# A change to a kernel

A Trainium2 kernel in raw Bass. Each change is traced through the code before it is run; then its result is given, and at the end why.

## The kernel

This version passes the check below. Parts that the changes do not touch are left out, as marked.

~~~python
import itertools
from contextlib import ExitStack
import concourse.bass as bass
import concourse.mybir as mybir
import numpy as np
F32 = mybir.dt.float32
F32R = mybir.dt.float32r
ALU = mybir.AluOpType
ACT = mybir.ActivationFunctionType
AX = mybir.AxisListType
P = 128
D = 512
NF = D // P
HEADS, HD = 16, 32
GROUPS = HEADS // 4
DFF = 2048
NM = DFF // P
TOK = 512
NB = TOK // P
SUP = 1024
CH = 32
NC = SUP // CH
NU = GROUPS * NC
TC = TOK // CH
TU = GROUPS * TC
# ... lines 26 to 29 left out
SHORT = {"allow_slow_non_contiguous": True}
# ... lines 31 to 44 left out
class Lane:
    def __init__(self, sem):
        self.sem, self.count, self.work, self.waited = sem, 0, [], {}
    def do(self, issue, *waits):
        self.wait(*waits)
        self.count += 1
        self.work.append(("do", issue, None))
        return self.sem, self.count
    def wait(self, *waits):
        for w in waits:
# ... lines 55 to 60 left out
            if self.waited.get(id(sem), 0) < value:
                self.waited[id(sem)] = value
                self.work.append(("wait", sem, value))
    def dma(self, box, out, src, *waits, **kw):
        self.wait(*waits)
        box.count += 16
        self.work.append(("dma", (out, src, kw), box.sem))
        return box.sem, box.count
    def run(self, eng):
        for kind, what, arg in self.work:
            if kind == "wait":
                eng.wait_ge(what, arg)
            elif kind == "do":
                what(eng).then_inc(self.sem, 1)
            else:
                out, src, kw = what
                eng.dma_start(out, src, **kw).then_inc(arg, 16)
# ... lines 78 to 80 left out
def macaron(nc, a, consts, out, x1_d, z_d, heads_d, beta_d, lt_d):
    T = a["L0_attn_x"].shape[1]
    NT, NS = T // TOK, T // SUP
    x_v = a["L0_attn_x"].rearrange("a (t b p) d -> (a t) p b d", b=NB, p=P)
    out_v = out.rearrange("a (t b p) d -> (a t) p b d", b=NB, p=P)
    x1_v = x1_d.rearrange("(t b p) d -> t p b d", b=NB, p=P)
    z_v = z_d.rearrange("(t b p) d -> t p b d", b=NB, p=P)
    top = ExitStack()
    with top:
        def sem(name):
            return top.enter_context(nc.semaphore(name))
        def box(name):
            return Box(sem(name))
        pe, act, dve, pool, sp = (Lane(sem(f"s_{n}")) for n in ("pe", "act", "dve", "pool", "sp"))
        lanes = (pe, act, dve, pool, sp)
        def sbuf(stack, name, shape, dt=F32):
            return stack.enter_context(nc.sbuf_tensor(name, shape, dt))
        bank = [top.enter_context(nc.psum_tensor(f"bank{i}", [P, 512], F32)) for i in range(8)]
        bank_read = [None] * 8
        cst = sbuf(top, "cst", [P, C_END])
        win = sbuf(top, "win", [P, NF, P])
        wout = sbuf(top, "wout", [P, D])
# ... lines 103 to 107 left out
        boutb = sbuf(top, "boutb", [P, D])
# ... lines 109 to 118 left out
        loads = [(cst[:, :], consts), (boutb[:, :], row(a["L0_ffn_bout"], D))]
        for h in range(2):
            r = slice(64 * h, 64 * h + 64)
            loads += [(win[:, :, r], a["L0_ffn_Win"].rearrange("(k p) m -> p k m", p=P)),
                      (wout[r, :], a["L0_ffn_Wout"]),
                      (w1t[r, :], W1[:, 8 * h:8 * h + 8]), (b1t[r, :], B1[:, 8 * h:8 * h + 8]),
                      (w2t[r, :], W2[:, 8 * h:8 * h + 8]), (bint[r, :], col(a["L0_ffn_bin_"]))]
        loads.append((b2t[0:64, :], col(a["L0_ffn_b2"])))
        for o, s in loads:
            par = sp.dma(d_par, o, s, zb2)
        half_w = act.do(lambda e: e.activation(wout[:, :], wout[:, :], ACT.Copy, scale=0.5), par)
        half_b = act.do(lambda e: e.activation(boutb[:, :], boutb[:, :], ACT.Copy, scale=0.5), par)
        fold = dve.do(lambda e: e.scalar_tensor_tensor(b1t[:, :], w1t[:, :], bint[:, 0:1], b1t[:, :],
                                                       ALU.mult, ALU.add), par)
        ready = [par, half_w, half_b, fold]
        def layernorm(buf, stats, mv, rs, nm, got, freed):
            for b in range(NB):
                t = dve.do(lambda e, b=b: e.bn_stats(stats[:, b, :], buf[:, b, :]), got)
                if b % 2:
                    yield
            def ag(e):
                for b in range(NB):
                    r = e.bn_aggr(mv[:, b, :], stats[:, b, :])
                return r
            t = dve.do(ag, t, freed)
            t = pool.do(lambda e: e.tensor_scalar(rs[:, :], mv[:, :, 1], LN_EPS, None, ALU.add), t, freed)
            t_rs = pool.do(lambda e: e.tensor_tensor(rs[:, :], rs[:, :], neg_half, ALU.pow), t)
            yield
            return dve.do(lambda e: e.scalar_tensor_tensor(nm[:, :], mv[:, :, 0], -1.0, rs[:, :],
                                                           ALU.mult, ALU.mult), t_rs)
        def apply_norm(dst, src, rs, nm, got, freed):
            return [act.do(lambda e, b=b: e.activation(dst[:, b, :], src[:, b, :], ACT.Identity,
                                                       bias=nm[:, b:b + 1], scale=rs[:, b:b + 1]),
                           got, freed) for b in range(NB)]
        def apply_norm_block(dst, src, rs, nm, b, got, freed):
            return act.do(lambda e: e.activation(dst[:, b, :], src[:, b, :], ACT.Identity, bias=nm[:, b:b + 1],
                                                 scale=rs[:, b:b + 1]), got, freed)
        def turn(src, f, bk, got):
            def go(e):
                for b in range(NB):
                    r = e.transpose(bank[bk][:, b * P:(b + 1) * P], src[:, b, f * P:(f + 1) * P], ident)
                return r
            return pe.do(go, got, par, bank_read[bk])
        def hidden(xT, got, bk, relu, g, g_free, R, key):
            def mm(e):
                for f in range(NF):
                    r = e.matmul(bank[bk][:, :], win[:, f, :], xT[:, f, :], start=f == 0, stop=f == NF - 1)
                return r
            R["win", key] = s = pe.do(mm, got, ready, bank_read[bk])
            acc = g_free
            for h in range(8):
                rb = relu[h % 2]
                t = act.do(lambda e, h=h, rb=rb: e.activation(rb["t"][:, :], bank[bk][:, :], ACT.Relu,
                                                              bias=b1t[:, h:h + 1], scale=w1t[:, h:h + 1]),
                           s, rb["read"], ready)
                if h == 0:
                    acc = dve.do(lambda e, rb=rb: e.tensor_scalar(g[:, :], rb["t"][:, :], w2t[:, 0:1],
                                                                  b2t[:, 0:1], ALU.mult, ALU.add), t, acc)
                else:
                    acc = dve.do(lambda e, h=h, rb=rb: e.scalar_tensor_tensor(
                        g[:, :], rb["t"][:, :], w2t[:, h:h + 1], g[:, :], ALU.mult, ALU.add), t, acc)
                rb["read"] = acc
                bank_read[bk] = t
                R["g", key] = acc
                if h % 2:
                    yield
        def ffn_out(g, got, buf, base, banks):
            done = []
            for b in range(NB):
                bk = banks[b % len(banks)]
                m = pe.do(lambda e, b=b, bk=bk: e.matmul(bank[bk][:, :], g[:, b * P:(b + 1) * P], wout[:, :],
                                                         start=True, stop=True), got, bank_read[bk])
                t = dve.do(lambda e, b=b, bk=bk: e.tensor_tensor(buf[:, b, :], bank[bk][:, :], buf[:, b, :],
                                                                 ALU.add), m, base)
                bank_read[bk] = t
                done.append(t)
            return done, m
        def add_row(buf, rowt, got):
# ... lines 197 to 214 stand in the diff
            return e.matmul(o, lhs[1], rhs[0], start=False, stop=last)
        def flat(v):
            return v.rearrange("p u j -> p (u j)")
        def bd_build(lane, dst, src, n, *waits):
            return lane.do(lambda e: e.tensor_tensor(
                dst, src.unsqueeze(2).broadcast_to([P, n, 4, CH]),
                bdmask.unsqueeze(1).unsqueeze(3).broadcast_to([P, n, 4, CH]), ALU.mult), *waits)
        def bd_build_act(lane, dst, src, n, *waits):
            def go(e):
                for h in range(4):
                    r = e.activation(dst[:, :, h, :], src, ACT.Copy, scale=bdmask[:, h:h + 1])
                return r
            return lane.do(go, *waits)
        def barrier():
# ... lines 229 to 235 stand in the diff
                hb = sbuf(st, "hb", [P, 5, TU, CH])
                rawk = sbuf(st, "rawk", [P, TU, CH])
                kbuf = sbuf(st, "kbuf", [P, TU, CH])
                kt = hb[:, KT1, :, :]
                ltb = sbuf(st, "ltb", [P, TU, CH])
                bs = sbuf(st, "bs", [P, TC, CH])
                bg = [sbuf(st, f"bg{i}", [P, TC, GROUPS]) for i in range(2)]
# ... lines 243 to 250 stand in the diff
                    wp[n] = w
                    pieces += [(a[f"L0_attn_w{n}"][k * P:(k + 1) * P, :], w[0][:, k, :], w[1][:, k, :])
                               for k in range(NF)]
                wbeta = rawk[:, 0:TC, :].rearrange("p (k x) c -> p k (x c)", k=NF)
                wb = sbuf(st, "wb_hi", [P, NF, P], F32R), sbuf(st, "wb_lo", [P, NF, P], F32R)
                bias = {n: sbuf(st, f"b{n}", [P, GROUPS]) for n in kinds}
                bbeta = sbuf(st, "bbeta", [P, 1])
                ln1 = sbuf(st, "ln1", [P, NF])
                d_w = box("d_w")
                z1 = pool.do(lambda e: e.memset(wbeta, 0.0))
                z2 = pool.do(lambda e: e.memset(bbeta[:, :], 0.0))
                wbraw = sbuf(st, "wbraw", [P, NF, HEADS])
                tw = sp.dma(d_w, wbraw[:, :, :], a["L0_attn_wbeta"].rearrange("(k p) h -> p k h", p=P), z2)
                for h in range(4):
                    tw = sp.dma(d_w, bbeta[32 * h:32 * h + GROUPS, :],
                                a["L0_attn_bbeta"].rearrange("(g h o) -> h g o", h=4, o=1)[h], **SHORT)
                for n in kinds:
                    tw = sp.dma(d_w, bias[n][:, :], a[f"L0_attn_b{n}"].rearrange("(g p) -> p g", p=P), **SHORT)
                tw = sp.dma(d_w, ln1[:, :], a["L0_attn_ln1_scale"].rearrange("(g p) -> p g", p=P), **SHORT)
                for h in range(4):
                    z1 = dve.do(lambda e, h=h: e.tensor_copy(wbeta[:, :, 32 * h:32 * h + GROUPS],
# ... lines 272 to 278 stand in the diff
                hT = sbuf(st, "hT_hi", [P, NF, TOK], F32R), sbuf(st, "hT_lo", [P, NF, TOK], F32R)
                relu = [dict(t=sbuf(st, f"relu{i}", [P, TOK]), read=None) for i in range(2)]
                g = [sbuf(st, f"g{i}", [P, TOK]) for i in range(2)]
                stats = [sbuf(st, f"stats{i}", [P, NB, 6]) for i in range(2)]
                mv = [sbuf(st, f"mv{i}", [P, NB, 2]) for i in range(2)]
                rs = [sbuf(st, f"rs{i}", [P, NB]) for i in range(2)]
                nm = [sbuf(st, f"nm{i}", [P, NB]) for i in range(2)]
                ri = sbuf(st, "ri", [P, NB])
                proj = [sbuf(st, f"proj{i}", [P, TOK]) for i in range(2)]
                d_x = [box(f"d_x{i}") for i in range(2)]
                d_x1 = [box(f"d_x1{i}") for i in range(2)]
                d_beta = [box(f"d_beta{i}") for i in range(2)]
                d_hb = {(n, g4): box(f"d_hb_{n}{g4}") for n in ("p", "v", "k", "q", "lt") for g4 in range(GROUPS)}
                T1 = {}
# ... lines 293 to 295 left out
                def front(t):
                    i = t % 2
                    got = sp.dma(d_x[i], X[i][:, :, :], x_v[t], x1_stored[i])
                    yield
                    tn = yield from layernorm(X[i], stats[0], mv[0], rs[0], nm[0], got, T1.get(("xn", t - 1)))
                    xn, xb = [], []
                    for b in range(NB):
                        xn += [apply_norm_block(Y[i], X[i], rs[0], nm[0], b, tn, T1.get(("hturn", t - 2)))]
                        xb += [dve.do(lambda e, b=b: e.tensor_tensor(X[i][:, b, :], X[i][:, b, :], boutb[:, :],
                                                                     ALU.add), xn[-1], half_b)]
                        T1["xn", t], T1["xb", t] = xn, xb
                        yield
# ... lines 308 to 315 left out
                def s3(t):
# ... lines 317 to 321 left out
                    tn = yield from layernorm(X[i], stats[1], mv[1], rs[1], nm[1], x1, T1.get(("h", t - 1)))
# ... lines 323 to 337 left out
                def turn_h(t, f):
                    hi, lo = hT
                    bk, free = next(turn_banks), T1.get(("proj", t - 1))
                    T1["hturn", t] = m = turn(Y[t % 2], f, bk, T1["h", t])
                    th = act.do(lambda e: e.activation(hi[:, f, :], bank[bk][:, :], ACT.Copy,
                                                       scale=ln1[:, f:f + 1]), m, free, tw)
                    T1["hT", t, f] = bank_read[bk] = dve.do(lambda e: e.scalar_tensor_tensor(
                        lo[:, f, :], bank[bk][:, :], ln1[:, f:f + 1], hi[:, f, :], ALU.mult, ALU.subtract),
                        m, th, free)
                def units(g4):
                    return slice(g4 * TC, (g4 + 1) * TC)
                turns = iter(range(1 << 30))
                def product_of(t, kind, g4=0):
                    n = next(turns)
                    bk, slot = n % 3, n % 2
                    w = wb if kind == "b" else wp[kind]
                    c = slice(g4 * P, (g4 + 1) * P)
# ... lines 355 to 361 stand in the diff
                                 "v": (proj[slot][:, :], proj_read[slot]),
                                 "k": (flat(rawk[:, u, :]), T1.get(("bd", t - 1, g4))),
                                 "q": (flat(hb[:, Q1, u, :]), [stored.get(("q", g4)), T1.get(("gram", t - 1, g4))])}[kind]
                    ev = act.do(lambda e: e.activation(
                        dst, bank[bk][:, :], ACT.Sigmoid if kind == "b" else ACT.Identity,
                        bias=bbeta[:, 0:1] if kind == "b" else bias[kind][:, g4:g4 + 1]), m, free)
                    bank_read[bk] = ev
                    if kind == "b":
                        q = dve.do(lambda e: e.transpose(bs[:, :, :].rearrange("p c g -> p (c g)"), proj[slot][:, :]),
                                   ev, T1.get(("bg", t - 1)))
                        proj_read[slot] = q
                        q = pool.do(lambda e: e.tensor_copy(bg[t % 2][:, :, :], bs[:, :, 0:GROUPS]), q,
                                    stored.get(("b", t % 2)), T1.get(("kb", t - 2)))
                        T1["bg", t] = q
                        stored["b", t % 2] = sp.dma(d_beta[t % 2], beta_d[t], bg[t % 2][:, :, :], q)
                    elif kind == "v":
                        proj_read[slot] = dve.do(lambda e: e.transpose(flat(hb[:, V1, u, :]), proj[slot][:, :]),
                                                 ev, stored.get(("v", g4)))
                        store(t, "v", V1, g4, proj_read[slot])
                    elif kind == "q":
                        T1["q", t, g4] = ev
                        store(t, "q", Q1, g4, ev)
                    else:
                        T1["k", t, g4] = ev
                def store(t, kind, slot, g4, got):
                    u = units(g4)
                    stored[kind, g4] = sp.dma(d_hb[kind, g4], heads_d[t, :, slot, u, :], hb[:, slot, u, :], got)
                def prepare(t, g4):
                    u = units(g4)
                    K = hb[:, K1, u, :]
                    q = dve.do(lambda e: e.transpose(flat(K), flat(rawk[:, u, :])), T1["k", t, g4],
# ... lines 393 to 399 stand in the diff
                                                          ALU.pow), q)
                    yield
                    yield
                    q = dve.do(lambda e: e.tensor_scalar(nrm[:, u], nrm[:, u], NORM_EPS, None, ALU.add), q)
                    q = dve.do(lambda e: e.reciprocal(rn[:, u], nrm[:, u]), q)
                    kn = dve.do(lambda e: e.tensor_tensor(K, K, rn[:, u].unsqueeze(2).broadcast_to([P, TC, HD]),
                                                          ALU.mult), q)
                    T1["kb", t] = kb = pool.do(lambda e: e.tensor_tensor(
                        kbuf[:, u, :], K, bg[t % 2][:, :, g4:g4 + 1].broadcast_to([P, TC, HD]), ALU.mult), kn,
                        T1["bg", t])
                    T1["kT", t, g4] = dve.do(lambda e: e.transpose(flat(hb[:, KT1, u, :]), flat(K)), kn)
                    store(t, "k", K1, g4, kn)
                    yield
                    yield
                    T1["kbT", t, g4] = dve.do(lambda e: e.transpose(flat(rawk[:, u, :]), flat(kbuf[:, u, :])), kb)
                    yield
                def spread(t, g4):
                    finish(prep[t, g4])
# ... lines 418 to 425 left out
                def gram(t, u):
                    k, g4 = (u // 4) % 4, u // TC
                    bk = 6 + k % 2
                    def mm(e):
                        for n in range(4):
                            r = e.matmul(bank[bk][:, n * WIDE:(n + 1) * WIDE].rearrange("p (s i) -> p s i", s=3),
                                         bdk[k][:, n, :, :].rearrange("p h j -> p (h j)"),
                                         hb[:, K1:KT1 + 1, u + n, :], start=True, stop=True)
                        return r
# ... lines 435 to 440 left out
                    t2 = dve.do(lambda e: e.tensor_tensor(
# ... lines 442 to 449 left out
                def finish(*chains):
                    for c in chains:
                        for _ in c:
                            pass
# ... lines 454 to 461 left out
                chains = [s2(1)]
# ... lines 463 to 523 left out
        def delta():
            with ExitStack() as st:
# ... lines 526 to 553 left out
                E = {}
                def load_tile(t):
                    i = t % 2
                    free = E.get(("tile", t - 2))
                    sp.dma(d_hd[i], hd[i][:, P2:Q2 + 1, :, :], heads_d[t], free)
                    got = sp.dma(d_hd[i], bg[i][:, :, :], beta_d[t], E.get(("hd", t - 2)))
# ... lines 560 to 567 left out
                def solver(s):
                    L = lt[s % 2]
                    got = sp.dma(d_ltl[s % 2], L[:, :, :].rearrange("p (g c) i -> p g c i", g=GROUPS), lt_d[s],
# ... lines 571 to 626 left out
                def products(c):
                    k, h = c % 2, hd[(c // TC) % 2]
                    def mm(e):
                        for n in range(4):
                            r = e.matmul(wide(UR, n), lhs(bdn[k][:, n, :, :]), h[:, V2:Q2 + 1, n * TC + c % TC, :],
                                         start=True, stop=True)
                        return r
# ... lines 634 to 644 left out
                def within_pe(c):
                    k, h = c % 2, hd[(c // TC) % 2]
                    def mm(bd, bk, made):
                        def go(e):
                            for n in range(4):
                                r = e.matmul(wide(bk, n), lhs(bd[k][:, n, :, :]), h[:, B2:V2 + 1, n * TC + c % TC, :],
                                             start=True, stop=True)
                            return r
                        return pe.do(go, made, E["hd", c // TC], bank_read[bk])
# ... lines 654 to 698 left out
                def residual(blk):
                    o2 = blk % 2
                    tx = sp.dma(d_x1b[o2], x1b[o2][:, :], x1_d[blk * P:(blk + 1) * P, :], E.get(("y", o2)))
                    yield
                    q = dve.do(lambda e: e.bn_stats(stat2[o2][:, :], x1b[o2][:, :]), tx)
                    q = dve.do(lambda e: e.bn_aggr(mv2[o2][:, :], stat2[o2][:, :]), q, E.get(("y", o2)))
                    q = pool.do(lambda e: e.tensor_scalar(rs2[o2][:, :], mv2[o2][:, 1:2], LN_EPS, None,
                                                          ALU.add), q, E.get(("y", o2)))
                    q = pool.do(lambda e: e.tensor_tensor(rs2[o2][:, :], rs2[o2][:, :], neg_half[:, 0:1],
                                                          ALU.pow), q)
                    yield
                    q = dve.do(lambda e: e.scalar_tensor_tensor(
                        nm2[o2][:, :], mv2[o2][:, 0:1], -1.0, rs2[o2][:, :], ALU.mult, ALU.mult), q)
                    y = act.do(lambda e: e.activation(zb[o2][:, :], x1b[o2][:, :], ACT.Identity,
                                                      bias=nm2[o2][:, 0:1], scale=rs2[o2][:, 0:1]),
                               q, E.get(("z", o2)))
                    E["y", o2] = y
                    yield
                    E["yb", o2] = pool.do(lambda e: e.tensor_tensor(zb[o2][:, :], zb[o2][:, :], bo[:, :],
                                                                    ALU.add), y, two)
                    yield
# ... lines 720 to 741 left out
                ahead = load_tile(1)
                chunks = NS * NC
                spread(0)
                for c in range(chunks + 7):
# ... lines 746 to 772 left out
                    if c % TC == 2 and c // TC >= 1 and c // TC + 1 < NT:
                        ahead = load_tile(c // TC + 1)
                    if c % TC in (2, 8, 9, 10, 11, 12):
                        advance(ahead, 1)
                    if c >= 6:
                        advance(res, 1)
                return [E["z", 0], E["z", 1]]
        stored2 = delta()
        barrier()
        for ln in lanes:
            ln.wait(stored2)
        def dense():
            with ExitStack() as st:
                w1 = sbuf(st, "w1_hi", [P, NF, DFF], F32R), sbuf(st, "w1_lo", [P, NF, DFF], F32R)
                w2 = sbuf(st, "w2_hi", [P, NM, D], F32R), sbuf(st, "w2_lo", [P, NM, D], F32R)
                b1m = sbuf(st, "b1m", [P, NM])
                ln2 = sbuf(st, "ln2", [P, NF])
# ... lines 790 to 797 stand in the diff
                g = sbuf(st, "g3", [P, TOK])
                stats = sbuf(st, "stats3", [P, NB, 6])
                mv = sbuf(st, "mv3", [P, NB, 2])
# ... lines 801 to 860 stand in the diff
                    th = act.do(lambda e: e.activation(gh[k][0][:, :], gl[k][:, :], ACT.Copy), t, R.get(("gh", k)))
                    tl = dve.do(lambda e: e.tensor_tensor(gh[k][1][:, :], gl[k][:, :], gh[k][0][:, :], ALU.subtract),
                                th, R.get(("gh", k)))
                    R["gl", k], R["up", m] = tl, tl
                def mlp_down(m):
                    k = m % 2
                    def mm(e):
                        for b in range(NB):
# ... lines 869 to 926 stand in the diff
        @block.sync
        def _(eng):
            sp.run(eng)
        @block.scalar
        def _(eng):
            act.run(eng)
        @block.vector
        def _(eng):
            dve.run(eng)
        @block.gpsimd
        def _(eng):
            pool.run(eng)
        @block.tensor
        def _(eng):
            pe.run(eng)
_INS = ['L0_attn_x', 'L0_attn_wq', 'L0_attn_bq', 'L0_attn_wk', 'L0_attn_bk', 'L0_attn_wv', 'L0_attn_bv',
        'L0_attn_wbeta', 'L0_attn_bbeta', 'L0_attn_wo', 'L0_attn_bo', 'L0_attn_w1', 'L0_attn_b1', 'L0_attn_w2',
        'L0_attn_b2', 'L0_attn_ln1_scale', 'L0_attn_ln2_scale', 'L0_ffn_Win', 'L0_ffn_bin_', 'L0_ffn_W1',
        'L0_ffn_b1', 'L0_ffn_W2', 'L0_ffn_b2', 'L0_ffn_Wout', 'L0_ffn_bout']
def kernel(**inputs):
# ... lines 947 to 959 left out
    shape = inputs['L0_attn_x'].shape
    T = shape[1]
    out = nc.dram_tensor("out", shape, f32, kind="ExternalOutput").ap()
    x1_d = nc.dram_tensor("x1_scratch", (T, D), f32).ap()
    z_d = nc.dram_tensor("z_scratch", (T, D), f32).ap()
    heads_d = nc.dram_tensor("heads_scratch", (T // TOK, P, 4, TU, CH), f32).ap()
    beta_d = nc.dram_tensor("beta_scratch", (T // TOK, P, TC, GROUPS), f32).ap()
    lt_d = nc.dram_tensor("lt_scratch", (T // SUP, P, GROUPS, NC, CH), f32).ap()
# ... lines 968 to 970 left out
~~~

## The check

Each version is built for the chip and then run in the instruction-level simulator with its race detector on. The run must end, and the outputs must be finite and agree with the reference within bounds. A version can fail by a data race, a semaphore race, a deadlock, NaN or inf, wrong values, a read of memory that it has not written, or a refusal by the build. The simulator fills memory that was never written with NaN and refuses most reads of bytes that still belong to an earlier tile. The race detector takes semaphore waits and drains, with what follows from them, as order. Queue order serves between TensorE's matmuls and transposes, except in the row-tile case below; on another engine it does not order a compute instruction's write after an earlier compute instruction's read, whatever the distance. It also counts as data races, when nothing orders them, two engines on one PSUM bank and 32-partition quadrant, reads included; two matmuls from different row tiles of one tiling mode into one bank and quadrant; and two Pool instructions in which different Q7 cores both read or both write the same 16 partitions, the cores being counted from each operand's start partition. A wait on an engine's compute instruction covers its earlier compute instructions. Most reads of SBUF or PSUM bytes last written under another tensor's name are refused, padding included.

## Change 1, to the kernel above

~~~diff
--- before.py
+++ after.py
@@ -197,18 +197,17 @@
             return [pool.do(lambda e, b=b: e.tensor_tensor(buf[:, b, :], buf[:, b, :], rowt[:, :], ALU.add),
                             got) for b in range(NB)]
         def load_split(pieces, stage, d_stage):
-            last = []
-            free = [None, None]
+            ends = []
+            free = [None] * len(stage)
             for i, (src, hi, lo) in enumerate(pieces):
-                s = stage[i % 2]
-                n = hi.shape[-1]
-                t = sp.dma(d_stage[i % 2], s[:, 0:n], src, free[i % 2])
-                th = act.do(lambda e, s=s, hi=hi, n=n: e.activation(hi, s[:, 0:n], ACT.Copy), t)
-                tl = dve.do(lambda e, s=s, hi=hi, lo=lo, n=n: e.tensor_tensor(lo, s[:, 0:n], hi, ALU.subtract),
-                            th)
-                free[i % 2] = tl
-                last = [th, tl]
-            return last
+                j = i % len(stage)
+                s = stage[j]
+                t = sp.dma(d_stage[j], s, src, free[j])
+                th = act.do(lambda e, s=s, hi=hi: e.activation(hi, s, ACT.Copy), t)
+                tl = dve.do(lambda e, s=s, hi=hi, lo=lo: e.tensor_tensor(lo, s, hi, ALU.subtract), th)
+                free[j] = tl
+                ends.append([th, tl])
+            return ends
         def product(e, o, lhs, rhs, first, last):
             e.matmul(o, lhs[0], rhs[0], start=first, stop=False)
             e.matmul(o, lhs[0], rhs[1], start=False, stop=False)
@@ -229,7 +228,7 @@
             now = [(ln.sem, ln.count) for ln in (pe, act, dve, pool) if ln.count]
             for ln in lanes:
                 ln.wait(now)
-        kinds = ("k", "q", "v")
+        kinds = ("v", "q", "k")
         def projections():
             with ExitStack() as st:
                 wp = {}
@@ -243,8 +242,8 @@
                 nrm = sbuf(st, "nrm", [P, TU])
                 rn = sbuf(st, "rn", [P, TU])
                 bdk = [sbuf(st, f"bdk{i}", [P, 4, 4, CH]) for i in range(4)]
-                stage = [flat(b[:, 0:TC, :]) for b in (kbuf, ltb)]
-                d_stage = [box(f"d_stage{i}") for i in range(2)]
+                stage = [flat(b[:, n * TC:(n + 1) * TC, :]) for b in (kbuf, ltb) for n in range(GROUPS)]
+                d_stage = [box(f"d_stage{i}") for i in range(len(stage))]
                 pieces = []
                 for n in kinds:
                     w = sbuf(st, f"w{n}_hi", [P, NF, D], F32R), sbuf(st, f"w{n}_lo", [P, NF, D], F32R)
@@ -272,7 +271,9 @@
                                                              wbraw[:, :, h:HEADS:4]), tw, z1)
                 t = act.do(lambda e: e.activation(wb[0][:, :, :], wbeta, ACT.Copy), z1)
                 t2 = dve.do(lambda e: e.tensor_tensor(wb[1][:, :, :], wbeta, wb[0][:, :, :], ALU.subtract), t)
-                w_ready = load_split(pieces, stage, d_stage) + [t, t2, tw]
+                split = load_split(pieces, stage, d_stage)
+                w_ready = {n: split[i * NF:(i + 1) * NF] + [tw] for i, n in enumerate(kinds)}
+                w_ready["b"] = [t, t2, tw]
                 X = [sbuf(st, f"X{i}", [P, NB, D]) for i in range(2)]
                 Y = [sbuf(st, f"Y{i}", [P, NB, D]) for i in range(2)]
                 xT = sbuf(st, "xT", [P, NF, TOK])
@@ -355,7 +356,7 @@
                     for f in range(NF):
                         m = pe.do(lambda e, f=f: product(e, bank[bk][:, :], (w[0][:, f, c], w[1][:, f, c]),
                                                          (hT[0][:, f, :], hT[1][:, f, :]), f == 0, f == NF - 1),
-                                  T1["hT", t, f], w_ready, bank_read[bk] if f == 0 else None)
+                                  T1["hT", t, f], w_ready[kind], bank_read[bk] if f == 0 else None)
                     T1["proj", t] = m
                     u = units(g4)
                     dst, free = {"b": (proj[slot][:, :], proj_read[slot]),
@@ -393,7 +394,7 @@
                                stored.get(("k", g4)), T1.get(("gram", t - 1, g4)))
                     yield
                     sq = act.do(lambda e: e.activation(kbuf[:, u, :], K, ACT.Square), q,
-                                T1.get(("kbT", t - 1, g4)), w_ready)
+                                T1.get(("kbT", t - 1, g4)), split)
                     yield
                     q = dve.do(lambda e: e.tensor_reduce(nrm[:, u], kbuf[:, u, :], AX.X, ALU.add), sq)
                     q = pool.do(lambda e: e.tensor_tensor(nrm[:, u], nrm[:, u], pos_half.broadcast_to([P, TC]),
@@ -790,8 +791,7 @@
                 b2b = sbuf(st, "b2b", [P, D])
                 hT = sbuf(st, "h2_hi", [P, NF, TOK], F32R), sbuf(st, "h2_lo", [P, NF, TOK], F32R)
                 xT = sbuf(st, "x2T", [P, NF, TOK])
-                Z = sbuf(st, "Z", [P, NB, D])
-                S = sbuf(st, "S", [P, NB, D])
+                Z = [sbuf(st, f"Z{i}", [P, NB, D]) for i in range(2)]
                 H = sbuf(st, "H", [P, NB, D])
                 gl = [sbuf(st, f"gl{i}", [P, TOK]) for i in range(2)]
                 gh = [(sbuf(st, f"gh{i}", [P, TOK], F32R), sbuf(st, f"glo{i}", [P, TOK], F32R)) for i in range(2)]
@@ -801,60 +801,62 @@
                 rs = sbuf(st, "rs3", [P, NB])
                 nm = sbuf(st, "nm3", [P, NB])
                 ss = sbuf(st, "ss3", [P, NB])
-                relu = [dict(t=sbuf(st, f"relu3{i}", [P, TOK]), read=None) for i in range(1)] * 2
+                relu = [dict(t=sbuf(st, f"relu3{i}", [P, TOK]), read=None) for i in range(2)]
                 d_w = box("d_w3")
-                d_Z, d_S, d_out = box("d_Z"), box("d_S"), box("d_out")
+                d_Z = [box(f"d_Z{i}") for i in range(2)]
+                d_out = [box(f"d_out{i}") for i in range(2)]
+                d_H = box("d_H")
+                R = {}
+                def load_z(t):
+                    return sp.dma(d_Z[t % 2], Z[t % 2][:, :, :], z_v[t], R.get(("out", t - 2)))
+                R["z", 0] = load_z(0)
                 tw = sp.dma(d_w, b1m[:, :], a["L0_attn_b1"].rearrange("(g p) -> p g", p=P), **SHORT)
                 tw = sp.dma(d_w, ln2[:, :], a["L0_attn_ln2_scale"].rearrange("(g p) -> p g", p=P), **SHORT)
                 tw = sp.dma(d_w, b2b[:, :], row(a["L0_attn_b2"], D))
-                pieces = []
-                for k in range(NF):
-                    for n in range(4):
-                        c = slice(n * D, (n + 1) * D)
-                        pieces.append((a["L0_attn_w1"][k * P:(k + 1) * P, c], w1[0][:, k, c], w1[1][:, k, c]))
-                for m in range(NM):
-                    pieces.append((a["L0_attn_w2"][m * P:(m + 1) * P, :], w2[0][:, m, :], w2[1][:, m, :]))
-                d_st3 = [box("d_st3a"), box("d_st3b")]
-                w_ready = load_split(pieces, [xT[:, 0, :], xT[:, 1, :]], d_st3) + [tw]
-                R = {}
-                def front(t):
-                    got = sp.dma(d_Z, Z[:, :, :], z_v[t], R.get("s"), R.get("hs"))
-                    def sq(e):
-                        for b in range(NB):
-                            r = e.activation(H[:, b, :], Z[:, b, :], ACT.Square, accum_out=ss[:, b:b + 1])
-                        return r
-                    q = act.do(sq, got, R.get("xturn"), R.get("hs"))
+                def rms(t):
+                    z, got = Z[t % 2], R["z", t]
+                    for b in range(NB):
+                        q = act.do(lambda e, b=b: e.activation(H[:, b, :], z[:, b, :], ACT.Square,
+                                                               accum_out=ss[:, b:b + 1]), got, R.get("xturn"),
+                                   R.get("x1z"), R.get("hs"))
+                        if b == 1:
+                            yield
                     q = dve.do(lambda e: e.tensor_scalar(ss[:, :], ss[:, :], 1.0 / D, RMS_EPS, ALU.mult, ALU.add), q)
                     q = pool.do(lambda e: e.tensor_tensor(ss[:, :], ss[:, :], neg_half, ALU.pow), q)
-                    h = [dve.do(lambda e, b=b: e.tensor_scalar(H[:, b, :], Z[:, b, :], ss[:, b:b + 1], None,
-                                                               ALU.mult), q) for b in range(NB)]
-                    R["hs"] = h
-                    for f in range(NF):
-                        bk = 6 + f % 2
-                        m = turn(H, f, bk, h)
-                        th = act.do(lambda e, f=f, bk=bk: e.activation(hT[0][:, f, :], bank[bk][:, :], ACT.Copy,
-                                                                       scale=ln2[:, f:f + 1]), m, R.get("w1"), tw)
-                        tl = dve.do(lambda e, f=f, bk=bk: e.scalar_tensor_tensor(
-                            hT[1][:, f, :], bank[bk][:, :], ln2[:, f:f + 1], hT[0][:, f, :], ALU.mult, ALU.subtract),
-                            th)
-                        bank_read[bk] = tl
-                    R["hT"], R["hturn"] = tl, m
+                    yield
+                    R["hs"] = [dve.do(lambda e, b=b: e.tensor_scalar(H[:, b, :], z[:, b, :], ss[:, b:b + 1], None,
+                                                                     ALU.mult), q) for b in range(NB)]
+                    yield
+                def turn_h(f):
+                    bk = 6 + f % 2
+                    R["hturn"] = m = turn(H, f, bk, R["hs"])
+                    th = act.do(lambda e: e.activation(hT[0][:, f, :], bank[bk][:, :], ACT.Copy,
+                                                       scale=ln2[:, f:f + 1]), m, R.get("up_pe"), tw)
+                    R["hT", f] = bank_read[bk] = dve.do(lambda e: e.scalar_tensor_tensor(
+                        hT[1][:, f, :], bank[bk][:, :], ln2[:, f:f + 1], hT[0][:, f, :], ALU.mult, ALU.subtract),
+                        th, R.get("up_pe"))
                 def residual(t):
-                    got = sp.dma(d_S, S[:, :, :], x1_v[t], R.get("out"))
-                    q = [pool.do(lambda e, b=b: e.tensor_tensor(S[:, b, :], S[:, b, :], Z[:, b, :], ALU.add), got)
-                         for b in range(NB)]
-                    R["s"] = q
-                    R["sb"] = add_row(S, b2b, [q, tw])
+                    z = Z[t % 2]
+                    got = sp.dma(d_H, H[:, :, :], x1_v[t], R.get("xturn"), R["hturn"])
+                    yield
+                    yield
+                    ends, sums = [], []
+                    for b in range(NB):
+                        q = pool.do(lambda e, b=b: e.tensor_tensor(z[:, b, :], z[:, b, :], H[:, b, :], ALU.add),
+                                    got, R["hs"])
+                        sums.append(q)
+                        ends.append(pool.do(lambda e, b=b: e.tensor_tensor(z[:, b, :], z[:, b, :], b2b[:, :],
+                                                                           ALU.add), q, tw))
+                        R["x1z"], R["sb", t] = sums, ends
+                        yield
                 def mlp_up(m):
                     bk, k = m % 2, m % 2
-                    def mm(e):
-                        c = slice(m * P, (m + 1) * P)
-                        for f in range(NF):
-                            r = product(e, bank[bk][:, :], (w1[0][:, f, c], w1[1][:, f, c]),
-                                        (hT[0][:, f, :], hT[1][:, f, :]), f == 0, f == NF - 1)
-                        return r
-                    t = pe.do(mm, R["hT"], w_ready, bank_read[bk])
-                    R["w1"] = t
+                    c = slice(m * P, (m + 1) * P)
+                    for f in range(NF):
+                        t = pe.do(lambda e, f=f: product(e, bank[bk][:, :], (w1[0][:, f, c], w1[1][:, f, c]),
+                                                         (hT[0][:, f, :], hT[1][:, f, :]), f == 0, f == NF - 1),
+                                  R["hT", f], w1_ready[m // 4], bank_read[bk] if f == 0 else None)
+                    R["up_pe"] = t
                     t = act.do(lambda e: e.activation(gl[k][:, :], bank[bk][:, :], ACT.Gelu_apprx_tanh,
                                                       bias=b1m[:, m:m + 1]), t, R.get(("gl", k)))
                     bank_read[bk] = t
@@ -869,58 +871,94 @@
                             r = product(e, bank[2 + b][:, :], [x[:, b * P:(b + 1) * P] for x in gh[k]],
                                         (w2[0][:, m, :], w2[1][:, m, :]), m == 0, m == NM - 1)
                         return r
-                    t = pe.do(mm, R["up", m], bank_read[2:6] if m == 0 else None)
+                    t = pe.do(mm, R["up", m], w2_ready[m], bank_read[2:6] if m == 0 else None)
                     R["gh", k], R["down"] = t, t
                 def x2(t):
+                    z, ends = Z[t % 2], []
+                    for b in range(NB):
+                        q = dve.do(lambda e, b=b: e.tensor_tensor(z[:, b, :], bank[2 + b][:, :], z[:, b, :], ALU.add),
+                                   R["down"], R["sb", t])
+                        bank_read[2 + b] = q
+                        ends.append(q)
+                    R["x2", t] = ends
+                def ffn(t):
+                    z = Z[t % 2]
+                    tn = yield from layernorm(z, stats, mv, rs, nm, R["x2", t], R.get("xn"))
+                    R["xn"] = xn = []
+                    xb = []
+                    for b in range(NB):
+                        xn.append(apply_norm_block(H, z, rs, nm, b, tn, [R["hturn"], R.get("xturn"), R.get("x1z")]))
+                        xb.append(pool.do(lambda e, b=b: e.tensor_tensor(z[:, b, :], z[:, b, :], boutb[:, :],
+                                                                         ALU.add), xn[-1]))
+                        if b == 1:
+                            yield
+                    yield
+                    for f in range(NF):
+                        bk = 6 + f % 2
+                        R["xturn"] = m = turn(H, f, bk, xn)
+                        R["xT"] = bank_read[bk] = act.do(lambda e, f=f, bk=bk: e.activation(
+                            xT[:, f, :], bank[bk][:, :], ACT.Copy), m, R.get(("win", 0)))
+                        if f % 2:
+                            yield
+                    yield from hidden(xT, R["xT"], 6, relu, g, R.get("wout"), R, 0)
                     ends = []
                     for b in range(NB):
-                        q = dve.do(lambda e, b=b: e.tensor_tensor(S[:, b, :], bank[2 + b][:, :], S[:, b, :], ALU.add),
-                                   R["down"], R["sb"])
-                        bank_read[2 + b] = q
+                        bk = 6 + b % 2
+                        R["wout"] = m = pe.do(lambda e, b=b, bk=bk: e.matmul(
+                            bank[bk][:, :], g[:, b * P:(b + 1) * P], wout[:, :], start=True, stop=True),
+                            R["g", 0], bank_read[bk])
+                        q = dve.do(lambda e, b=b, bk=bk: e.tensor_tensor(z[:, b, :], bank[bk][:, :], z[:, b, :],
+                                                                         ALU.add), m, xb)
+                        bank_read[bk] = q
                         ends.append(q)
-                    R["x2"] = ends
-                def ffn_front(t):
-                    tn = yield from layernorm(S, stats, mv, rs, nm, R["x2"], R.get("xn"))
-                    xn = apply_norm(H, S, rs, nm, tn, [R["hturn"], R.get("xturn")])
-                    R["xn"] = xn
-                    R["xb"] = add_row(S, boutb, xn)
-                    for f in range(NF):
-                        bk = 6 + f % 2
-                        m = turn(H, f, bk, xn)
-                        e_ = act.do(lambda e, f=f, bk=bk: e.activation(xT[:, f, :], bank[bk][:, :], ACT.Copy), m,
-                                    R.get(("win", 0)), w_ready)
-                        bank_read[bk] = e_
-                    R["xT"], R["xturn"] = e_, m
-                def ffn_mid(t):
-                    return hidden(xT, R["xT"], 6, relu, g, R.get("wout"), R, 0)
-                def ffn_end(t):
-                    x3, R["wout"] = ffn_out(g, R["g", 0], S, R["xb"], (7,))
-                    R["out"] = sp.dma(d_out, out_v[t], S[:, :, :], x3)
-                def run(c):
-                    for _ in c:
-                        pass
-                front(0)
+                        if b % 2:
+                            yield
+                    R["out", t] = sp.dma(d_out[t % 2], out_v[t], z[:, :, :], ends)
+                def finish(*chains):
+                    for c in chains:
+                        for _ in c:
+                            pass
+                finish(rms(0))
+                for f in range(NF):
+                    turn_h(f)
+                stage = [xT[:, f, :] for f in range(NF)] + [Z[1][:, b, :] for b in range(NB)]
+                d_st3 = [box(f"d_st3{i}") for i in range(len(stage))]
+                pieces = []
+                for n in range(4):
+                    c = slice(n * D, (n + 1) * D)
+                    pieces += [(a["L0_attn_w1"][k * P:(k + 1) * P, c], w1[0][:, k, c], w1[1][:, k, c])
+                               for k in range(NF)]
+                pieces += [(a["L0_attn_w2"][m * P:(m + 1) * P, :], w2[0][:, m, :], w2[1][:, m, :])
+                           for m in range(NM)]
+                split = load_split(pieces, stage, d_st3)
+                w1_ready, w2_ready = [split[4 * n:4 * n + 4] for n in range(4)], split[16:]
+                R["out", -1] = R["win", 0] = split[-8:]
                 for t in range(NT):
+                    after = ffn(t - 1) if t else iter(())
+                    left = itertools.chain(after, residual(t))
                     for m in range(NM):
                         mlp_up(m)
+                        if m == NM - 1 and t + 1 < NT:
+                            finish(left, ahead)
+                            turn_h(0)
+                            turn_h(1)
                         if m:
                             mlp_down(m - 1)
-                        if t and m == 1:
-                            run(ffn_front(t - 1))
-                        if t and m == 4:
-                            run(ffn_mid(t - 1))
-                        if t and m == 9:
-                            ffn_end(t - 1)
-                        if m == 11:
-                            residual(t)
+                        next(left, 0)
+                        if m == NM - 4 and t + 1 < NT:
+                            R["z", t + 1] = load_z(t + 1)
+                            ahead = rms(t + 1)
+                        if m > NM - 4 and t + 1 < NT:
+                            next(ahead, 0)
                     if t + 1 < NT:
-                        front(t + 1)
+                        turn_h(2)
+                        turn_h(3)
+                    else:
+                        finish(left)
                     mlp_down(NM - 1)
                     x2(t)
-                run(ffn_front(NT - 1))
-                run(ffn_mid(NT - 1))
-                ffn_end(NT - 1)
-                return R["out"]
+                finish(ffn(NT - 1))
+                return [R["out", NT - 2], R["out", NT - 1]]
         stored3 = dense()
         sp.wait(stored1, stored2, stored3)
         block = top.enter_context(nc.Block())
~~~

### Trace

Step 1. Hunks in order.
- `load_split`: ring length becomes `len(stage)`, and one `[th, tl]` pair is returned per piece.
- `kinds` becomes v, q, k.
- The projection stage becomes 8 slices of `kbuf` and `ltb`, with 8 boxes `d_stage`.
- `w_ready` becomes a dict per kind; the `Square` in `prepare` waits on `split`.
- Dense: `S` goes, `Z` is doubled, two `relu3` tiles, `d_Z[2]`, `d_out[2]`, `d_H`.
- Dense: `front` is split into `load_z`, `rms`, `turn_h`; `residual` becomes a generator through `H`; `mlp_up` and `mlp_down` wait per piece; `ffn` is a generator; the main loop interleaves the generators; the dense stage is 4 slices of `xT` and 4 of `Z[1]`.

Step 2. `load_split`. There are 8 slots. Piece 0 uses slot 0, piece 8 reuses it with `free[0]` = piece 0's `tl`. That DVE instruction waits `th`, and `th` waits the DMA, so both readers precede the rewrite. Each box has one DMA in flight, so no wait can be met by another DMA's increments. Each slice is TC*CH = 512 columns, the width of every piece. The returned lists nest two deep; `add_row(S, b2b, [q, tw])` already passed such nesting to `wait`, though the flattening lines are left out.

Step 3. Projections. Does product "k" overwrite `rawk` while `wbeta`, a view of it, is still read? The ACT write of `rawk` waits matmul `m`, which waits the k pieces' `tl`. Those come after `t2` on DVE, and a wait on a compute instruction covers the engine's earlier compute instructions. ACT's read `t` precedes `t2`. Closed by k being last in `kinds`. The bias and `bbeta` reads follow `m`, which waits `tw`, the last `d_w` count.
Does `kbuf` get squares while still staging? `T1.get(("kbT", t - 1, g4)), split` waits every piece. The write into `ltb` stands in left-out lines; the visible gram chain comes after `prepare`, hence after `split`.

Step 4. Dense set-up. `load_z(0)` fills `Z[0]`; `rms(0)` squares into `H`, DVE rewrites `H`, PE turns it. `tw` covers three DMAs on `d_w3` at its final count. The stage uses `xT` and `Z[1]`; `split[-8:]` covers all 8 slots (32 pieces). `R["out", -1]` guards `load_z(1)` and `R["win", 0]` guards the first `xT` writes. `w1` pieces run n-major, so `w1_ready[m // 4]` covers columns of block m; `split[16:][m]` is row block m of `w2`. All staging views are written by DMA under their own names before reading.

Step 5. Space. `S` and the second `Z` cancel; growth is one 2048-byte `relu3` tile. `C_END` is left out, so the total cannot be formed.

Step 6. Loop, t = 0. `left` is `residual(0)` alone. Call m=0 issues the `H` DMA after `hturn`; calls m=2 to m=5 issue the four pool pairs. At m=12 `load_z(1)` waits `R["out", -1]`. At m=13 `rms(1)` starts, and its Square waits `x1z`, now the four pool reads of `H`. Closed for this trip: `H` has no open reader. At m=15, `turn_h(0)` waits `up_pe` from `mlp_up(15)`, so `hT` is free.

Step 7. Loop, a middle trip, t = 1 with t + 1 < NT. `left` is `ffn(0)` then `residual(1)`. Yields in `ffn`: layernorm b=1, b=3 and one more: 3. The normalise loop at b==1, then after the loop: 5. Turns f=1, 3: 7. `hidden` h=1,3,5,7: 11. Output loop b=1, 3: 13. The statement `R["out", t] = sp.dma(...)` stands after yield 13. One `next(left, 0)` per m means call 13 falls at m=12 and stops at yield 13, before the output DMA is recorded.

Step 8. At m=12 the next lines run `R["z", t + 1] = load_z(t + 1)`, that is `load_z(2)` into `Z[0]`, waiting `R.get(("out", 0))`. Is that key set? It is set only by call 14, at m=13. So the value is None and the DMA carries no wait on `ffn(0)`. Meanwhile `ffn(0)` reads and writes `Z[0]`: DVE `tensor_tensor(z...)`, the ACT normalise, the pool `boutb` add, and afterwards the output DMA. Does any earlier sync-lane wait cover them? The sync lane's earlier entries are the staging loads and the `H` load of `residual(0)`, all older than `x2(0)`. Nothing orders `load_z(2)` after those `Z[0]` accesses. The output DMA is on the same queue later, but the Trainium skill says two DMAs on one queue are not ordered by it.

Step 9. `H` in the same trip. Call 14 at m=13 also enters `residual(1)` and issues its DMA into `H`, stopping at yield 14. Immediately `next(ahead, 0)` starts `rms(2)`, whose Square writes `H` waiting `xturn`, `x1z` and `hs`. `x1z` still holds `residual(0)`'s sums; the reads of trip 1 are only recorded by `finish(left, ahead)` at m=15. So the ACT write and the `d_H` DMA write are unordered, and the pool could read squares in place of x1. A second independent conflict.

Step 10. Which trips apply? They need t >= 1 and t + 1 < NT, so NT >= 3. T is not printed; NT = T // 512 and T is used in units of SUP = 1024, so only T = 1024 avoids it. The delta code, `c // TC >= 1 and c // TC + 1 < NT` and `lt[s % 2]`, serves longer inputs. At NT = 2, trip t=1 skips the loads and `finish(left)` closes before `x2(1)`.

Step 11. The rest. Banks 6 and 7 shared by `turn_h`, the ffn turns, `hidden` and the output matmuls all go through `bank_read`. `ffn`'s `H` write waits `hturn`, `xturn`, `x1z`, set by then, except `xturn` in `ffn(0)`, before which no ffn turn has read `H`. The last `ffn(NT - 1)` is finished whole. Both final output counts are returned. No wait cycle appears: the faulty loads lack waits rather than adding them.

Step 12. Weighing. The unguarded `load_z(t + 1)` is recorded on every build with NT >= 3, and the race detector needs no unlucky timing. Wrong values from clobbered `Z` or `H` would rank behind it. The remaining doubt is a T of 1024, where the printed lines show no fault. The forecast is a data race on `Z`, with `H` next.

Verdict before the run: it fails with a data race (chance of passing: 33 in 100).

### Result

The version failed with a data race.

~~~text
RaceCondition: Single-core race (core 0)
READ(Z0) without proper synchronization with prior op WRITE(Z0) that updates d_Z0 to 32, but this READ only waited on d_Z0 >= 16. The prior op is SDMA packets on HWDGE queue of SP (qSPDynamicHW) engines 0,1,2,3,4,5,6,7,8,9,10,11,12,13,14,15 (#612 on engine 0).
Prior Instruction I-1319 :  SP DMACopy out=[dt.float32@Z0_set:[[2048, 128], [512, 4], [1, 512]]] in=[dt.float32@z_scratch_set+524288:[[512, 128], [65536, 4], [1, 512]]] queue=qSPDynamicHW mode=Copy oob_is_err=True cce_op=AluOpType.bypass single_packet=False ant_dge_precooked=True  update:S[d_Z0]+=16
Current Instruction I-18816 :  PL TensorTensor wait:S[s_dve]>=4216 out=[dt.float32@Z0_set:[[2048, 128], [1, 512]]] in=[dt.float32@Z0_set:[[2048, 128], [1, 512]], dt.float32@H_set:[[2048, 128], [1, 512]]] op=AluOpType.add  update:S[s_pool]++1
~~~

## Trying a fix

Step 8 found it: `z_scratch_set+524288` (2 x 512 x 512) is tile 2, which raises `d_Z0` to 32, and the Pool add is `residual(0)`, whose data needed only 16. Draining `left` before `load_z(t + 1)` records `R["out", t - 1]` and also closes step 9.

~~~diff
--- before.py
+++ after.py
@@ -947,4 +947,5 @@
                         next(left, 0)
                         if m == NM - 4 and t + 1 < NT:
+                            finish(left)
                             R["z", t + 1] = load_z(t + 1)
                             ahead = rms(t + 1)
~~~

In a middle trip `finish(left)` records the output DMA, so `load_z(t + 1)` waits for it and, through it, for every access of that `Z` tile. It also records the four Pool sums in `x1z` before `rms(t + 1)` squares into `H`. At t = 0 the chain is already empty. All waits name earlier recorded work, so no cycle arises, and space is unchanged. The remaining risk is a separate fault hidden behind this race. Chance of passing: 88 in 100.

The patched version passed the check.

The patched version passed, which confirms that draining `left` closes the reported race; it was not run on a chip. `finish(left)` cures the fault by making the key exist when it is looked up. It gives up some interleaving: in a middle trip the output DMA, the `H` load and the Pool adds are all recorded at m = 12, no longer spread over m = 13 to 15. The `H` conflict had no run of its own.

## Why change 1 failed

A dictionary wait holds only if its key was recorded before the call, since `R.get` gives None otherwise. Before the change one `Z` served, its load waited for `R.get("s"), R.get("hs")`, and `residual(t)` at m = 11 had set the first. A chip could be harmed: tile 2 can overwrite `Z[0]` while tile 0 needs it. The Trainium skill's page "Trainium Architecture — The Big Picture" says that engines run in parallel and synchronize only through semaphores.

The trace in hindsight. Step 8 decided it, with the right unset key. False in step 8: "The sync lane's earlier entries are the staging loads and the `H` load of `residual(0)`"; `load_z(1)`, from t = 0, m = 12, stands between, waiting for `split[-8:]`. That step listed only `ffn(0)` as victim; the reported one is earlier, `residual(0)`'s Pool add. Step 7's 13 yields recount correctly. Step 10's doubt is settled: a tile 2 load means NT of at least 3. Step 9's `H` conflict follows from the code but is not in the message; the patched version lacks it, since `residual(t)` is finished at m = 12 and `rms(t + 1)` starts at m = 13. Step 3 left the `ltb` write on left-out lines. Its "Closed by k being last in `kinds`" gives a false reason: `t2` is issued on DVE before `load_split`, so every piece's `tl` follows it whatever the order of `kinds`.

To carry over. When a change interleaves generators that record wait keys as they run, count yields against calls to show that, wherever an earlier use of the buffer is not ordered by another wait, its key is already set, and set for that use, when `.get` looks it up: a missing key gives no wait at all, and a key left from an older use, as `x1z` in step 9, gives one that is too weak.
